# A change to a kernel

A Trainium2 kernel in Tile for eight cores. Each change is traced through the code before it is run; then its result is given, and at the end why.

## The inputs

From the reference program:

~~~python
kernel_name = 'mk_rec_standalone_d1_rec_r8_39ea29'
_drawn_inputs = setup_float32
def setup_float32(seed: int=0):
    np.random.seed(seed)
    _w = jnp.asarray
    def _rec_inputs():
        import jax
        import jax.numpy as jnp
        _rk = jax.random.key(0)
        r_features = jax.random.uniform(jax.random.fold_in(_rk, 1), (512, 2, 5128), jnp.float32, 0.0, 1)
        r_stm = 0.00782532 + 1.00527 * jax.random.normal(jax.random.fold_in(_rk, 2), (512, 2, 1), jnp.float32)
        return (r_features, r_stm)
    r_features, r_stm = _rec_inputs()
    def _L0_rec_setup():
        import jax, jax.numpy as jnp
        import numpy as np
        B, P, NUM_FEATURES, M = (512, 2, 5128, 512)
        key = jax.random.key(0)
        ks = jax.random.split(key, 8)
        return {'features': jax.random.uniform(ks[0], (B, P, NUM_FEATURES), dtype=jnp.float32), 'stm': jax.random.normal(ks[1], (B, P, 1), dtype=jnp.float32), 'W_ft': jax.random.normal(ks[2], (M, NUM_FEATURES), dtype=jnp.float32) * 0.01, 'b_ft': jax.random.normal(ks[3], (M,), dtype=jnp.float32) * 0.01, 'W1': jax.random.normal(ks[4], (32, 2 * M), dtype=jnp.float32) * 0.05, 'b1': jax.random.normal(ks[5], (32,), dtype=jnp.float32) * 0.05, 'W2': jax.random.normal(ks[6], (1, 32), dtype=jnp.float32) * 0.1, 'b2': jax.random.normal(ks[7], (1,), dtype=jnp.float32) * 0.1}
    _L0_rec_all = _L0_rec_setup()
    _L0_rec_in = {k: v for k, v in _L0_rec_all.items() if k in ('W_ft', 'b_ft', 'W1', 'b1', 'W2', 'b2')}
    del _L0_rec_all
    return {'r_features': r_features, 'r_stm': r_stm, 'L0_rec_W_ft': _L0_rec_in['W_ft'], 'L0_rec_b_ft': _L0_rec_in['b_ft'], 'L0_rec_W1': _L0_rec_in['W1'], 'L0_rec_b1': _L0_rec_in['b1'], 'L0_rec_W2': _L0_rec_in['W2'], 'L0_rec_b2': _L0_rec_in['b2']}
def setup_float32(seed=0):
    import zlib
    import numpy as np
    out = dict(_drawn_inputs(seed))
    spreads = {}
    factors = {'L0_rec_b_ft': 2.8}
    for name, (base, spread) in spreads.items():
        noise = np.random.default_rng([zlib.crc32(name.encode()), seed]).standard_normal(out[name].shape)
        drawn = base * np.exp(spread * noise) if base else spread * noise
        out[name] = jnp.asarray(drawn.astype(out[name].dtype))
    for name, factor in factors.items():
        out[name] = (out[name] * factor).astype(out[name].dtype)
    return out
def setup_inputs():
    return {k: jnp.asarray(v).astype(jnp.bfloat16) for k, v in setup_float32(0).items()}
~~~

## The kernel

This version passes the check below.

~~~python
from concourse import bass, mybir
from concourse.libnrt import (
    PhysicalAddress,
    get_dma_mask_from_physical,
    logical_to_physical_core_id,
)
from concourse.masks import make_identity
CHIP = 8
NODE = 128
AX = ("core_a", "core_b", "hbm")
KT = 5
FS = 641
PAIRS = [("A", 4), ("B", 6), ("C", 2)]
STEP = {0: ("s", 1, 0)}
for _j, (_n, _q) in enumerate(PAIRS):
    for _s in range(2):
        STEP[1 + 2 * _j + _s] = (_n, _q, _s)
def input_shard_spec():
    return {
        "L0_rec_W_ft": (None, AX),
        "r_stm": (AX, None, None),
    }
def _mask(src, dst, n):
    free = get_dma_mask_from_physical(src, dst)
    eng = [e for e in range(16) if free >> e & 1][:n]
    return sum(1 << e for e in eng), len(eng)
def kernel(tc, ins, outs):
    nc = tc.nc
    bf = mybir.dt.bfloat16
    f32 = mybir.dt.float32
    A = mybir.AluOpType
    ET = mybir.EngineType
    COPY = mybir.ActivationFunctionType.Copy
    X, W = ins["r_features"], ins["L0_rec_W_ft"]
    Xr = X[:, :, :].rearrange("b p f -> (b p) f")
    out = outs[0]
    with (
        tc.sbuf_pool(name="s", bufs=1) as pool,
        tc.psum_pool(name="ptb", bufs=2) as ptb,
        tc.psum_pool(name="pacc", bufs=3) as pacc,
        tc.psum_pool(name="pone", bufs=1) as pone,
    ):
        wn = pool.tile([128, 4, FS], bf, name="wn")
        xn = [pool.tile([128, 640], bf, name=f"xn{s}") for s in range(3)]
        xp = {n: pool.tile([128, 8, 160], bf, name=f"xp{n}") for n in "BC"}
        xo = pool.tile([128, 4, 160], bf, name="xo")
        xos = pool.tile([128, 4, 160], bf, name="xos")
        wt = pool.tile([128, KT, 512], bf, name="wt")
        xt = {i: pool.tile([128, KT, 128], bf, name=f"xt{i}") for i in (0, 1, 2, 7)}
        xtp = {n: pool.tile([128, KT, 256], bf, name=f"xtp{n}") for n in "BC"}
        part = [pool.tile([128, 512], bf, name=f"part{s}") for s in range(7)]
        slots = ["s"] + [f"{n}{j}" for n, _ in PAIRS for j in range(2)]
        recv = {n: pool.tile([128, 512], bf, name=f"recv{n}") for n in slots}
        sums = {n: pool.tile([128, 512], bf, name=f"sum{n}") for n in ("A", "SA", "B", "SAB")}
        ident = pool.tile([128, 128], bf, name="ident")
        diag = pool.tile([128, 128], bf, name="diag")
        junk = pool.tile([128, 512], bf, name="junk")
        xln = pool.tile([128, 8], bf, name="xln")
        xls = pool.tile([128, 9], bf, name="xls")
        xl9 = pool.tile([9, 128], bf, name="xl9")
        wl9 = pool.tile([9, 512], bf, name="wl9")
        wlr = pool.tile([1, 512], bf, name="wlr")
        stm_c = pool.tile([128, 1], bf, name="stm_c")
        stm_f = pool.tile([128, 1], f32, name="stm_f")
        stm_p = pool.tile([128, 4], bf, name="stm_p")
        stm_pf = pool.tile([128, 4], f32, name="stm_pf")
        w1n = pool.tile([32, 1024], bf, name="w1n")
        w1t = pool.tile([128, 8, 32], bf, name="w1t")
        b1r = pool.tile([1, 32], bf, name="b1r")
        b2r = pool.tile([1, 1], bf, name="b2r")
        w2c = pool.tile([32, 1], bf, name="w2c")
        ones = pool.tile([1, 64], bf, name="ones")
        warm = pool.tile([1, 64], bf, name="warm")
        l1 = [pool.tile([128, 2, 128], bf, name=f"l1{h}") for h in range(2)]
        l2 = pool.tile([32, 64], bf, name="l2")
        res = pool.tile([1, 64], bf, name="res")
        gat = pool.tile([1, 8, 64], bf, name="gat")
        red = [pone.tile([128, 2, 128], f32, name=f"red{h}") for h in range(2)]
        misc = pone.tile([128, 512], f32, name="misc")
        def xor(p, s):
            return (p | s) - (p & s)
        for mb in range(4):
            nc.sync.dma_start(out=wn[:, mb, :], in_=W[128 * mb : 128 * mb + 128, :])
        pid = nc.scalar.partition_id()
        f0 = pid * FS
        nc.scalar.dma_start(out=xn[0][:], in_=Xr[bass.ds(xor(pid, 1) * 128, 128), bass.ds(f0, 640)])
        pair = xor(pid & 6, 4) * 128
        for s in range(2):
            nc.scalar.dma_start(out=xn[1 + s][:], in_=Xr[bass.ds(pair + 128 * s, 128), bass.ds(f0, 640)])
        pid2 = nc.sync.partition_id()
        g0 = pid2 * FS
        def quarter(dst, row, n, i):
            nc.sync.dma_start(
                out=dst[32 * i : 32 * i + 32],
                in_=Xr[bass.ds(row, n), bass.ds(g0 + 160 * i, 160)].rearrange("(j b) c -> b j c", b=32),
            )
        for n, q in PAIRS[1:]:
            row = xor(pid2 & 6, q) * 128
            for i in range(4):
                quarter(xp[n], row, 256, i)
        stm = ins["r_stm"]
        for i in range(4):
            quarter(xo, pid2 * 128, 128, i)
        for i in range(4):
            nc.sync.dma_start(
                out=stm_p[32 * i : 32 * i + 32, :],
                in_=stm[:, :, :].rearrange("b p o -> (b p o)").rearrange("(j b) -> b j", b=32),
            )
        nc.sync.dma_start(out=stm_c[:], in_=stm[:, :, :].rearrange("b p o -> (b p) o"))
        nc.sync.dma_start(out=xln[:], in_=Xr[bass.ds(pid2 * 128, 128), 640 : 8 * FS : FS])
        nc.sync.dma_start(out=w1n[:], in_=ins["L0_rec_W1"][:, :])
        nc.sync.dma_start(out=wl9[8:9, :], in_=ins["L0_rec_b_ft"][:].unsqueeze(0))
        nc.sync.dma_start(out=b1r[:], in_=ins["L0_rec_b1"][:].unsqueeze(0))
        nc.sync.dma_start(out=b2r[:], in_=ins["L0_rec_b2"][:].unsqueeze(0))
        nc.sync.dma_start(out=w2c[:], in_=ins["L0_rec_W2"][:, :].rearrange("o k -> k o"))
        with (
            tc.manual_schedule(engines={ET.PE, ET.DVE, ET.Activation}),
            tc.collective(
                replica_groups=[list(range(8))],
                shared_outs=[r[:] for r in recv.values()] + [gat[:], wl9[0:8, :]],
                sems=9,
            ) as cc,
        ):
            nc.vector.memset(junk[:], 0.0)
            nc.vector.memset(ones[:], 1.0)
            nc.vector.memset(gat[:], 0.0)
            make_identity(nc, ident[:])
            nc.scalar.copy(warm[:], ones[:])
            for w in (512, 512, 512, 512, 256):
                nc.tensor.matmul(misc[:, 0:w], lhsT=junk[:, 0:128], rhs=junk[:, 0:w], start=True, stop=True)
            def transposes(src):
                v = src[:, 0:640].rearrange("p (c k) -> p k c", k=KT)
                t = ptb.tile([128, KT, 128], bf, name="tb")
                for k in range(KT):
                    nc.tensor.transpose(t[:, k, :], v[:, k], ident[:])
                return t
            def dve_xpose(dst, src):
                v = src[:].rearrange("p j (a k) -> p k j a", k=KT)
                for k in range(KT):
                    nc.vector.transpose(dst[:, k, :], v[:, k])
            def lhs(i, k):
                if i in xt:
                    return xt[i][:, k, :]
                s = (i - 3) % 2
                return xtp["B" if i < 5 else "C"][:, k, 128 * s : 128 * s + 128]
            def mm(i):
                a = pacc.tile([128, 512], f32, name="acc")
                for k in range(KT):
                    nc.tensor.matmul(a[:], lhsT=lhs(i, k), rhs=wt[:, k, :], start=k == 0, stop=k == KT - 1)
                return a
            def evac(i, a):
                nc.scalar.copy(part[i][:], a[:])
            def into_red(src, dg, last=False):
                for mb in range(4):
                    nc.tensor.matmul(
                        red[mb // 2][:, mb % 2, :], lhsT=src[:, 128 * mb : 128 * mb + 128], rhs=dg,
                        start=False, stop=last, skip_group_check=True,
                    )
            sem = {n: cc.sems[k] for k, n in enumerate(slots)}
            cnt = {}
            def send(steps):
                for arm in tc.SwitchCoreId([ET.Pool], n=2 * NODE):
                    par = arm.node_id_4 & 1
                    rank = arm.logical % CHIP
                    base = arm.logical % NODE - rank
                    src = arm.pa.phys % NODE
                    for i in steps:
                        n, q, s = STEP[i]
                        if n == "s":
                            to, slot = rank ^ 1, "s"
                        else:
                            to, slot = ((rank & 6) ^ q) + s, f"{n}{rank & 1}"
                        dst = logical_to_physical_core_id(base + to, par, trn_type="TRN2")
                        pa = PhysicalAddress.from_phys(dst)
                        mask, cnt[slot] = _mask(src, dst, 8 if q & 4 else 16)
                        cc.remote_dma(
                            recv[slot][:], part[i][:], remote_sem=sem[slot],
                            pid=pa.pnc, routing_id=pa.rid, dma_engine_mask=mask,
                        )
            def arrived(names):
                for n in names:
                    cc.wait_inc(sem[n], cnt[n], acquire=[recv[n][:]])
            def add(dst, x, y):
                nc.vector.tensor_tensor(dst[:], x[:], y[:], op=A.add)
            for mb in range(4):
                t = transposes(wn[:, mb, :])
                nc.vector.tensor_copy(wt[:, :, 128 * mb : 128 * mb + 128], t[:])
            t = transposes(xn[0])
            nc.vector.tensor_copy(xt[0][:, 0:2], t[:, 0:2])
            nc.scalar.copy(xt[0][:, 2:5], t[:, 2:5])
            t = transposes(xn[1])
            nc.vector.tensor_copy(xt[1][:], t[:])
            a0 = mm(0)
            for mb in range(4):
                nc.tensor.matmul(
                    misc[0:1, 128 * mb : 128 * mb + 128],
                    lhsT=wn[:, mb, 640:641], rhs=ident[:], start=True, stop=True,
                )
            evac(0, a0)
            t = transposes(xn[2])
            nc.vector.tensor_copy(xt[2][:], t[:])
            nc.scalar.copy(wlr[:], misc[0:1, :])
            cc.remote_dma_broadcast_einops(
                wl9[0:8, :], wlr[:], remote_sem=cc.sems[8], repeat="R p f -> S (R p) f"
            )
            dve_xpose(xtp["B"], xp["B"])
            a1 = mm(1)
            evac(1, a1)
            a2 = mm(2)
            evac(2, a2)
            dve_xpose(xtp["C"], xp["C"])
            a3 = mm(3)
            nc.scalar.copy(stm_pf[:], stm_p[:])
            evac(3, a3)
            send([0, 1, 2, 3])
            for j in range(4):
                nc.scalar.activation(xos[:, j, :], xo[:, j, :], COPY, scale=stm_pf[:, j : j + 1])
            a4 = mm(4)
            evac(4, a4)
            dve_xpose(xt[7], xos)
            arrived(("s", "A0", "A1"))
            nc.scalar.copy(stm_f[:], stm_c[:])
            nc.scalar.activation(xls[:, 0:8], xln[:], COPY, scale=stm_f[:, 0:1])
            nc.scalar.copy(xls[:, 8:9], stm_c[:])
            nc.scalar.activation(diag[:], ident[:], COPY, scale=stm_f[:, 0:1])
            add(sums["A"], recv["A0"], recv["A1"])
            add(sums["SA"], sums["A"], recv["s"])
            a5 = mm(5)
            evac(5, a5)
            a6 = mm(6)
            nc.vector.tensor_copy(part[6][:, 0:256], a6[:, 0:256])
            nc.scalar.copy(part[6][:, 256:512], a6[:, 256:512])
            send([4, 5, 6])
            for mb in range(4):
                for k in range(KT):
                    nc.tensor.matmul(
                        red[mb // 2][:, mb % 2, :], lhsT=wt[:, k, 128 * mb : 128 * mb + 128], rhs=xt[7][:, k, :],
                        start=(mb % 2 == 0 and k == 0), stop=False, skip_group_check=True,
                    )
            tl = ptb.tile([9, 128], bf, name="tb")
            nc.tensor.transpose(tl[:], xls[:], ident[:])
            nc.scalar.copy(xl9[:], tl[:])
            wtp = ptb.tile([128, 8, 32], bf, name="tb")
            for c in range(8):
                nc.tensor.transpose(wtp[:, c, :], w1n[:, 128 * c : 128 * c + 128], ident[0:32, 0:32])
            nc.scalar.copy(w1t[:], wtp[:])
            cc.wait_inc(cc.sems[8], 16, acquire=[wl9[0:8, :]])
            arrived(("B0", "B1", "C0", "C1"))
            add(sums["B"], recv["B0"], recv["B1"])
            add(sums["SAB"], sums["SA"], sums["B"])
            into_red(wl9, xl9[:])
            into_red(sums["SAB"], diag[:])
            for h in range(2):
                for n in ("C0", "C1"):
                    for mb in (2 * h, 2 * h + 1):
                        nc.tensor.matmul(
                            red[h][:, mb % 2, :], lhsT=recv[n][:, 128 * mb : 128 * mb + 128], rhs=diag[:],
                            start=False, stop=n == "C1", skip_group_check=True,
                        )
                nc.vector.tensor_scalar(l1[h][:], red[h][:], 0.0, 1.0, op0=A.max, op1=A.min)
            ps2 = misc[0:32, 0:64]
            nc.tensor.matmul(ps2, lhsT=b1r[:], rhs=ones[:], start=True, stop=False)
            for mb in range(4):
                for p in range(2):
                    nc.tensor.matmul(
                        ps2, lhsT=w1t[:, 4 * p + mb, :], rhs=l1[mb // 2][:, mb % 2, p::2],
                        start=False, stop=(mb == 3 and p == 1),
                    )
            nc.vector.tensor_scalar(l2[:], ps2, 0.0, 1.0, op0=A.max, op1=A.min)
            ps3 = pacc.tile([1, 64], f32, name="acc")
            nc.tensor.matmul(ps3[:], lhsT=b2r[:], rhs=ones[:], start=True, stop=False)
            nc.tensor.matmul(ps3[:], lhsT=w2c[:], rhs=l2[:], start=False, stop=True)
            nc.vector.tensor_copy(res[:], ps3[:])
            for arm in tc.SwitchCoreId([ET.Pool], n=2 * NODE):
                par = arm.node_id_4 & 1
                rank = arm.logical % CHIP
                base = arm.logical % NODE - rank
                dst = logical_to_physical_core_id(base, par, trn_type="TRN2")
                pa = PhysicalAddress.from_phys(dst)
                mask, n = _mask(arm.pa.phys % NODE, dst, 16)
                mask &= -mask
                cc.remote_dma(
                    gat[:, rank, :], res[:], remote_sem=cc.sems[7],
                    pid=pa.pnc, routing_id=pa.rid, dma_engine_mask=mask,
                )
            for arm in tc.SwitchCoreId([ET.Pool], n=2 * NODE):
                if arm.logical % CHIP == 0:
                    cc.wait_inc(cc.sems[7], 8, acquire=[gat[:]])
        nc.sync.dma_start(out=out[:, :].rearrange("(x n) o -> x (n o)", x=1), in_=gat[:].rearrange("p r n -> p (r n)"))
~~~

## The check

Each version is built for the chip and then run in the instruction-level simulator with its race detector on. The run must end, and the outputs must be finite and agree with the reference within bounds. A version can fail by a data race, a semaphore race, a deadlock, NaN or inf, wrong values, a read of memory that it has not written, or a refusal by the build. The simulator fills memory that was never written with NaN and refuses most reads of bytes that still belong to an earlier tile. Tile gives a tile its slot at its first write; tiles of one tag take their slots in the order in which the code first writes them, while other ready work may be reordered; a deadlock over slots is found when the kernel is built.

## Change 1, to the kernel above

~~~diff
--- before.py
+++ after.py
@@ -11,10 +11,8 @@
 KT = 5
 FS = 641
 PAIRS = [("A", 4), ("B", 6), ("C", 2)]
-STEP = {0: ("s", 1, 0)}
-for _j, (_n, _q) in enumerate(PAIRS):
-    for _s in range(2):
-        STEP[1 + 2 * _j + _s] = (_n, _q, _s)
+STEP = {2 * _j + _s: (_n, _q, _s) for _j, (_n, _q) in enumerate(PAIRS) for _s in range(2)}
+STEP[6] = ("s", 1, 0)
 def input_shard_spec():
     return {
         "L0_rec_W_ft": (None, AX),
@@ -36,35 +34,37 @@
     out = outs[0]
     with (
         tc.sbuf_pool(name="s", bufs=1) as pool,
-        tc.psum_pool(name="ptb", bufs=2) as ptb,
+        tc.psum_pool(name="ptb", bufs=3) as ptb,
         tc.psum_pool(name="pacc", bufs=3) as pacc,
         tc.psum_pool(name="pone", bufs=1) as pone,
     ):
         wn = pool.tile([128, 4, FS], bf, name="wn")
-        xn = [pool.tile([128, 640], bf, name=f"xn{s}") for s in range(3)]
+        xn = [pool.tile([128, 640], bf, name=f"xn{s}") for s in range(2)]
         xp = {n: pool.tile([128, 8, 160], bf, name=f"xp{n}") for n in "BC"}
+        xb = pool.tile([128, 4, 160], bf, name="xb")
         xo = pool.tile([128, 4, 160], bf, name="xo")
         xos = pool.tile([128, 4, 160], bf, name="xos")
         wt = pool.tile([128, KT, 512], bf, name="wt")
-        xt = {i: pool.tile([128, KT, 128], bf, name=f"xt{i}") for i in (0, 1, 2, 7)}
-        xtp = {n: pool.tile([128, KT, 256], bf, name=f"xtp{n}") for n in "BC"}
-        part = [pool.tile([128, 512], bf, name=f"part{s}") for s in range(7)]
-        slots = ["s"] + [f"{n}{j}" for n, _ in PAIRS for j in range(2)]
-        recv = {n: pool.tile([128, 512], bf, name=f"recv{n}") for n in slots}
-        sums = {n: pool.tile([128, 512], bf, name=f"sum{n}") for n in ("A", "SA", "B", "SAB")}
+        xt = [pool.tile([128, KT, 128], bf, name=f"xt{i}") for i in range(8)]
+        part = [pool.tile([128, 512], bf, name=f"part{s}") for s in range(6)]
+        part += [pool.tile([128, 256], bf, name=f"part6{h}") for h in range(2)]
+        recv = {f"{n}{j}": pool.tile([128, 512], bf, name=f"recv{n}{j}") for n, _ in PAIRS for j in range(2)}
+        recv |= {f"s{h}": pool.tile([128, 256], bf, name=f"recvs{h}") for h in range(2)}
+        slots = list(recv)
+        sums = {n: pool.tile([128, 512], bf, name=f"sum{n}") for n in ("A", "B", "AB", "C", "ABC")}
         ident = pool.tile([128, 128], bf, name="ident")
         diag = pool.tile([128, 128], bf, name="diag")
         junk = pool.tile([128, 512], bf, name="junk")
-        xln = pool.tile([128, 8], bf, name="xln")
-        xls = pool.tile([128, 9], bf, name="xls")
-        xl9 = pool.tile([9, 128], bf, name="xl9")
+        xln = pool.tile([32, 4, 8], bf, name="xln")
+        xls = pool.tile([32, 4, 32], bf, name="xls")
+        xl9 = pool.tile([32, 128], bf, name="xl9")
         wl9 = pool.tile([9, 512], bf, name="wl9")
-        wlr = pool.tile([1, 512], bf, name="wlr")
+        wlr = pool.tile([4, 128], bf, name="wlr")
         stm_c = pool.tile([128, 1], bf, name="stm_c")
         stm_f = pool.tile([128, 1], f32, name="stm_f")
         stm_p = pool.tile([128, 4], bf, name="stm_p")
         stm_pf = pool.tile([128, 4], f32, name="stm_pf")
-        w1n = pool.tile([32, 1024], bf, name="w1n")
+        w1n = pool.tile([128, 8, 32], bf, name="w1n")
         w1t = pool.tile([128, 8, 32], bf, name="w1t")
         b1r = pool.tile([1, 32], bf, name="b1r")
         b2r = pool.tile([1, 1], bf, name="b2r")
@@ -76,40 +76,37 @@
         res = pool.tile([1, 64], bf, name="res")
         gat = pool.tile([1, 8, 64], bf, name="gat")
         red = [pone.tile([128, 2, 128], f32, name=f"red{h}") for h in range(2)]
-        misc = pone.tile([128, 512], f32, name="misc")
         def xor(p, s):
             return (p | s) - (p & s)
         for mb in range(4):
             nc.sync.dma_start(out=wn[:, mb, :], in_=W[128 * mb : 128 * mb + 128, :])
         pid = nc.scalar.partition_id()
         f0 = pid * FS
-        nc.scalar.dma_start(out=xn[0][:], in_=Xr[bass.ds(xor(pid, 1) * 128, 128), bass.ds(f0, 640)])
         pair = xor(pid & 6, 4) * 128
         for s in range(2):
-            nc.scalar.dma_start(out=xn[1 + s][:], in_=Xr[bass.ds(pair + 128 * s, 128), bass.ds(f0, 640)])
+            nc.scalar.dma_start(out=xn[s][:], in_=Xr[bass.ds(pair + 128 * s, 128), bass.ds(f0, 640)])
         pid2 = nc.sync.partition_id()
         g0 = pid2 * FS
-        def quarter(dst, row, n, i):
-            nc.sync.dma_start(
-                out=dst[32 * i : 32 * i + 32],
-                in_=Xr[bass.ds(row, n), bass.ds(g0 + 160 * i, 160)].rearrange("(j b) c -> b j c", b=32),
-            )
+        def quarters(dst, row, n):
+            for i in range(4):
+                nc.sync.dma_start(
+                    out=dst[32 * i : 32 * i + 32],
+                    in_=Xr[bass.ds(row, n), bass.ds(g0 + 160 * i, 160)].rearrange("(j b) c -> b j c", b=32),
+                )
         for n, q in PAIRS[1:]:
-            row = xor(pid2 & 6, q) * 128
-            for i in range(4):
-                quarter(xp[n], row, 256, i)
-        stm = ins["r_stm"]
+            quarters(xp[n], xor(pid2 & 6, q) * 128, 256)
+        quarters(xb, xor(pid2, 1) * 128, 128)
+        quarters(xo, pid2 * 128, 128)
+        stm = ins["r_stm"][:, :, :].rearrange("b p o -> (b p o)")
         for i in range(4):
-            quarter(xo, pid2 * 128, 128, i)
+            nc.sync.dma_start(out=stm_p[32 * i : 32 * i + 32, :], in_=stm.rearrange("(j b) -> b j", b=32))
+        nc.sync.dma_start(out=stm_c[:], in_=stm.unsqueeze(1))
+        for j in range(4):
+            nc.sync.dma_start(out=xln[:, j, :], in_=Xr[bass.ds(pid2 * 128 + 32 * j, 32), 640 : 8 * FS : FS])
+        nc.sync.dma_start(out=wl9[8:9, :], in_=ins["L0_rec_b_ft"][:].unsqueeze(0))
+        w1v = ins["L0_rec_W1"][:, :].rearrange("n (c i a) -> i n c a", i=4, a=32)
         for i in range(4):
-            nc.sync.dma_start(
-                out=stm_p[32 * i : 32 * i + 32, :],
-                in_=stm[:, :, :].rearrange("b p o -> (b p o)").rearrange("(j b) -> b j", b=32),
-            )
-        nc.sync.dma_start(out=stm_c[:], in_=stm[:, :, :].rearrange("b p o -> (b p) o"))
-        nc.sync.dma_start(out=xln[:], in_=Xr[bass.ds(pid2 * 128, 128), 640 : 8 * FS : FS])
-        nc.sync.dma_start(out=w1n[:], in_=ins["L0_rec_W1"][:, :])
-        nc.sync.dma_start(out=wl9[8:9, :], in_=ins["L0_rec_b_ft"][:].unsqueeze(0))
+            nc.sync.dma_start(out=w1n[32 * i : 32 * i + 32], in_=w1v[i])
         nc.sync.dma_start(out=b1r[:], in_=ins["L0_rec_b1"][:].unsqueeze(0))
         nc.sync.dma_start(out=b2r[:], in_=ins["L0_rec_b2"][:].unsqueeze(0))
         nc.sync.dma_start(out=w2c[:], in_=ins["L0_rec_W2"][:, :].rearrange("o k -> k o"))
@@ -118,42 +115,39 @@
             tc.collective(
                 replica_groups=[list(range(8))],
                 shared_outs=[r[:] for r in recv.values()] + [gat[:], wl9[0:8, :]],
-                sems=9,
+                sems=len(slots) + 2,
             ) as cc,
         ):
             nc.vector.memset(junk[:], 0.0)
             nc.vector.memset(ones[:], 1.0)
             nc.vector.memset(gat[:], 0.0)
+            nc.vector.memset(xls[:], 0.0)
             make_identity(nc, ident[:])
             nc.scalar.copy(warm[:], ones[:])
+            idle = pacc.tile([128, 512], f32, name="acc")
             for w in (512, 512, 512, 512, 256):
-                nc.tensor.matmul(misc[:, 0:w], lhsT=junk[:, 0:128], rhs=junk[:, 0:w], start=True, stop=True)
+                nc.tensor.matmul(idle[:, 0:w], lhsT=junk[:, 0:128], rhs=junk[:, 0:w], start=True, stop=True)
             def transposes(src):
                 v = src[:, 0:640].rearrange("p (c k) -> p k c", k=KT)
                 t = ptb.tile([128, KT, 128], bf, name="tb")
                 for k in range(KT):
                     nc.tensor.transpose(t[:, k, :], v[:, k], ident[:])
                 return t
-            def dve_xpose(dst, src):
-                v = src[:].rearrange("p j (a k) -> p k j a", k=KT)
-                for k in range(KT):
-                    nc.vector.transpose(dst[:, k, :], v[:, k])
-            def lhs(i, k):
-                if i in xt:
-                    return xt[i][:, k, :]
-                s = (i - 3) % 2
-                return xtp["B" if i < 5 else "C"][:, k, 128 * s : 128 * s + 128]
-            def mm(i):
+            def dve_xpose(i, src):
+                v = src.rearrange("p j (a k) -> p k j a", k=KT)
+                for k in range(KT):
+                    nc.vector.transpose(xt[i][:, k, :], v[:, k])
+            def mm(i, lo=0, hi=512):
                 a = pacc.tile([128, 512], f32, name="acc")
                 for k in range(KT):
-                    nc.tensor.matmul(a[:], lhsT=lhs(i, k), rhs=wt[:, k, :], start=k == 0, stop=k == KT - 1)
+                    nc.tensor.matmul(
+                        a[:, 0 : hi - lo], lhsT=xt[i][:, k, :], rhs=wt[:, k, lo:hi], start=k == 0, stop=k == KT - 1
+                    )
                 return a
-            def evac(i, a):
-                nc.scalar.copy(part[i][:], a[:])
-            def into_red(src, dg, last=False):
-                for mb in range(4):
-                    nc.tensor.matmul(
-                        red[mb // 2][:, mb % 2, :], lhsT=src[:, 128 * mb : 128 * mb + 128], rhs=dg,
+            def into_red(src, dg, h, last=False):
+                for m in range(2):
+                    nc.tensor.matmul(
+                        red[h][:, m, :], lhsT=src[:, 128 * m : 128 * m + 128], rhs=dg,
                         start=False, stop=last, skip_group_check=True,
                     )
             sem = {n: cc.sems[k] for k, n in enumerate(slots)}
@@ -165,9 +159,9 @@
                     base = arm.logical % NODE - rank
                     src = arm.pa.phys % NODE
                     for i in steps:
-                        n, q, s = STEP[i]
+                        n, q, s = STEP[min(i, 6)]
                         if n == "s":
-                            to, slot = rank ^ 1, "s"
+                            to, slot = rank ^ 1, f"s{i - 6}"
                         else:
                             to, slot = ((rank & 6) ^ q) + s, f"{n}{rank & 1}"
                         dst = logical_to_physical_core_id(base + to, par, trn_type="TRN2")
@@ -177,100 +171,91 @@
                             recv[slot][:], part[i][:], remote_sem=sem[slot],
                             pid=pa.pnc, routing_id=pa.rid, dma_engine_mask=mask,
                         )
-            def arrived(names):
+            def arrived(*names):
                 for n in names:
                     cc.wait_inc(sem[n], cnt[n], acquire=[recv[n][:]])
             def add(dst, x, y):
                 nc.vector.tensor_tensor(dst[:], x[:], y[:], op=A.add)
+            def half_of(src, h):
+                return src[:, 256 * h : 256 * h + 256]
             for mb in range(4):
                 t = transposes(wn[:, mb, :])
                 nc.vector.tensor_copy(wt[:, :, 128 * mb : 128 * mb + 128], t[:])
             t = transposes(xn[0])
-            nc.vector.tensor_copy(xt[0][:, 0:2], t[:, 0:2])
-            nc.scalar.copy(xt[0][:, 2:5], t[:, 2:5])
+            nc.vector.tensor_copy(xt[0][:], t[:])
             t = transposes(xn[1])
-            nc.vector.tensor_copy(xt[1][:], t[:])
-            a0 = mm(0)
-            for mb in range(4):
-                nc.tensor.matmul(
-                    misc[0:1, 128 * mb : 128 * mb + 128],
-                    lhsT=wn[:, mb, 640:641], rhs=ident[:], start=True, stop=True,
-                )
-            evac(0, a0)
-            t = transposes(xn[2])
-            nc.vector.tensor_copy(xt[2][:], t[:])
-            nc.scalar.copy(wlr[:], misc[0:1, :])
+            nc.scalar.copy(xt[1][:], t[:])
+            tw = ptb.tile([4, 128], f32, name="tb")
+            nc.tensor.matmul(tw[:], lhsT=wn[:, :, 640], rhs=ident[:], start=True, stop=True)
+            nc.scalar.copy(wlr[:], tw[:])
             cc.remote_dma_broadcast_einops(
-                wl9[0:8, :], wlr[:], remote_sem=cc.sems[8], repeat="R p f -> S (R p) f"
+                wl9[0:8, :], wlr[:], remote_sem=cc.sems[len(slots)], repeat="R p f -> S R (p f)"
             )
-            dve_xpose(xtp["B"], xp["B"])
-            a1 = mm(1)
-            evac(1, a1)
-            a2 = mm(2)
-            evac(2, a2)
-            dve_xpose(xtp["C"], xp["C"])
-            a3 = mm(3)
+            for i in range(4):
+                a = mm(i)
+                nc.scalar.copy(part[i][:], a[:])
+            for i in range(2, 6):
+                n = "BC"[(i - 2) // 2]
+                s = i % 2
+                dve_xpose(i, xp[n][:, 4 * s : 4 * s + 4, :])
+            send([0, 1, 2, 3])
             nc.scalar.copy(stm_pf[:], stm_p[:])
-            evac(3, a3)
-            send([0, 1, 2, 3])
+            a = mm(4)
+            nc.scalar.copy(part[4][:], a[:])
             for j in range(4):
                 nc.scalar.activation(xos[:, j, :], xo[:, j, :], COPY, scale=stm_pf[:, j : j + 1])
-            a4 = mm(4)
-            evac(4, a4)
-            dve_xpose(xt[7], xos)
-            arrived(("s", "A0", "A1"))
+            dve_xpose(6, xb[:])
             nc.scalar.copy(stm_f[:], stm_c[:])
-            nc.scalar.activation(xls[:, 0:8], xln[:], COPY, scale=stm_f[:, 0:1])
-            nc.scalar.copy(xls[:, 8:9], stm_c[:])
+            a = mm(5)
+            nc.scalar.copy(part[5][:], a[:])
             nc.scalar.activation(diag[:], ident[:], COPY, scale=stm_f[:, 0:1])
+            dve_xpose(7, xos[:])
+            arrived("A0", "A1", "B0", "B1")
             add(sums["A"], recv["A0"], recv["A1"])
-            add(sums["SA"], sums["A"], recv["s"])
-            a5 = mm(5)
-            evac(5, a5)
-            a6 = mm(6)
-            nc.vector.tensor_copy(part[6][:, 0:256], a6[:, 0:256])
-            nc.scalar.copy(part[6][:, 256:512], a6[:, 256:512])
-            send([4, 5, 6])
+            add(sums["B"], recv["B0"], recv["B1"])
+            add(sums["AB"], sums["A"], sums["B"])
+            nc.vector.transpose(w1t[:].rearrange("p c n -> p (c n)"), w1n[:].rearrange("p c n -> p (c n)"))
+            nc.vector.tensor_tensor(
+                xls[:, :, 0:8], xln[:], stm_p[0:32, :].unsqueeze(2).to_broadcast([32, 4, 8]), op=A.mult
+            )
+            nc.vector.tensor_copy(xls[:, :, 8], stm_p[0:32, :])
+            nc.vector.transpose(xl9[:], xls[:].rearrange("b j a -> b (j a)"))
+            for h in range(2):
+                a = mm(6, 256 * h, 256 * h + 256)
+                nc.scalar.copy(part[6 + h][:], a[:, 0:256])
+            send([4, 5, 6, 7])
             for mb in range(4):
                 for k in range(KT):
                     nc.tensor.matmul(
                         red[mb // 2][:, mb % 2, :], lhsT=wt[:, k, 128 * mb : 128 * mb + 128], rhs=xt[7][:, k, :],
                         start=(mb % 2 == 0 and k == 0), stop=False, skip_group_check=True,
                     )
-            tl = ptb.tile([9, 128], bf, name="tb")
-            nc.tensor.transpose(tl[:], xls[:], ident[:])
-            nc.scalar.copy(xl9[:], tl[:])
-            wtp = ptb.tile([128, 8, 32], bf, name="tb")
-            for c in range(8):
-                nc.tensor.transpose(wtp[:, c, :], w1n[:, 128 * c : 128 * c + 128], ident[0:32, 0:32])
-            nc.scalar.copy(w1t[:], wtp[:])
-            cc.wait_inc(cc.sems[8], 16, acquire=[wl9[0:8, :]])
-            arrived(("B0", "B1", "C0", "C1"))
-            add(sums["B"], recv["B0"], recv["B1"])
-            add(sums["SAB"], sums["SA"], sums["B"])
-            into_red(wl9, xl9[:])
-            into_red(sums["SAB"], diag[:])
-            for h in range(2):
-                for n in ("C0", "C1"):
-                    for mb in (2 * h, 2 * h + 1):
-                        nc.tensor.matmul(
-                            red[h][:, mb % 2, :], lhsT=recv[n][:, 128 * mb : 128 * mb + 128], rhs=diag[:],
-                            start=False, stop=n == "C1", skip_group_check=True,
-                        )
+            cc.wait_inc(cc.sems[len(slots)], 16, acquire=[wl9[0:8, :]])
+            arrived("C0", "C1", "s0", "s1")
+            add(sums["C"], recv["C0"], recv["C1"])
+            add(sums["ABC"], sums["AB"], sums["C"])
+            for h in range(2):
+                into_red(half_of(wl9, h), xl9[0:9, :], h)
+            for h in range(2):
+                into_red(half_of(sums["ABC"], h), diag[:], h)
+            ps2t = pacc.tile([128, 512], f32, name="acc")
+            ps2 = ps2t[0:32, 0:64]
+            nc.tensor.matmul(ps2, lhsT=b1r[:], rhs=ones[:], start=True, stop=False)
+            for h in range(2):
+                into_red(recv[f"s{h}"], diag[:], h, True)
                 nc.vector.tensor_scalar(l1[h][:], red[h][:], 0.0, 1.0, op0=A.max, op1=A.min)
-            ps2 = misc[0:32, 0:64]
-            nc.tensor.matmul(ps2, lhsT=b1r[:], rhs=ones[:], start=True, stop=False)
             for mb in range(4):
                 for p in range(2):
                     nc.tensor.matmul(
                         ps2, lhsT=w1t[:, 4 * p + mb, :], rhs=l1[mb // 2][:, mb % 2, p::2],
                         start=False, stop=(mb == 3 and p == 1),
                     )
+            ps3t = pacc.tile([128, 512], f32, name="acc")
+            ps3 = ps3t[0:1, 0:64]
+            nc.tensor.matmul(ps3, lhsT=b2r[:], rhs=ones[:], start=True, stop=False)
             nc.vector.tensor_scalar(l2[:], ps2, 0.0, 1.0, op0=A.max, op1=A.min)
-            ps3 = pacc.tile([1, 64], f32, name="acc")
-            nc.tensor.matmul(ps3[:], lhsT=b2r[:], rhs=ones[:], start=True, stop=False)
-            nc.tensor.matmul(ps3[:], lhsT=w2c[:], rhs=l2[:], start=False, stop=True)
-            nc.vector.tensor_copy(res[:], ps3[:])
+            nc.tensor.matmul(ps3, lhsT=w2c[:], rhs=l2[:], start=False, stop=True)
+            nc.vector.tensor_copy(res[:], ps3)
             for arm in tc.SwitchCoreId([ET.Pool], n=2 * NODE):
                 par = arm.node_id_4 & 1
                 rank = arm.logical % CHIP
@@ -280,10 +265,10 @@
                 mask, n = _mask(arm.pa.phys % NODE, dst, 16)
                 mask &= -mask
                 cc.remote_dma(
-                    gat[:, rank, :], res[:], remote_sem=cc.sems[7],
+                    gat[:, rank, :], res[:], remote_sem=cc.sems[len(slots) + 1],
                     pid=pa.pnc, routing_id=pa.rid, dma_engine_mask=mask,
                 )
             for arm in tc.SwitchCoreId([ET.Pool], n=2 * NODE):
                 if arm.logical % CHIP == 0:
-                    cc.wait_inc(cc.sems[7], 8, acquire=[gat[:]])
+                    cc.wait_inc(cc.sems[len(slots) + 1], 8, acquire=[gat[:]])
         nc.sync.dma_start(out=out[:, :].rearrange("(x n) o -> x (n o)", x=1), in_=gat[:].rearrange("p r n -> p (r n)"))
~~~

### Trace

1. Hunks in order.
   - STEP: 0..5 become A0, A1, B0, B1, C0, C1, and 6 becomes the "s" step.
   - Pools: `ptb` goes from 2 to 3 buffers and `misc` goes. `xn` has 2 tiles, `xb` is new, and `xt` is a list of 8 tiles replacing `xt`/`xtp`. `part` is 6 full tiles plus 2 halves, and `recv` gains `s0`, `s1`. `xln`, `xls`, `xl9`, `wlr` and `w1n` change shape.
   - Loads: partner block through `quarters(xb, ...)`, `xln` in four pieces, `w1n` in four blocks.
   - Collective: `sems=len(slots) + 2`, `xls` zeroed, warm-up into an "acc" tile.
   - Helpers: `dve_xpose(i, src)`, `mm(i, lo, hi)`, `into_red(src, dg, h, last)`.
   - send/arrived: slot `s{i - 6}`, variadic names.
   - Body: transposes for `xt[0]`, `xt[1]`; `tw`; a loop of four `mm`; a loop of four `dve_xpose`; then send, `mm(4)`, `mm(5)`, DVE transposes for `xl9` and `w1t`, halves of step 6, and the tail.

2. PSUM space. `ptb` takes 3 banks: a [128, 5, 128] bf16 tile is 1280 bytes, within one 2 KiB bank. `pacc` takes 3. `red0` and `red1` are 1024 bytes each, padded to a bank, so 2. The sum is 8 of 8 banks. It fits.

3. Semaphores. `slots` is A0, A1, B0, B1, C0, C1, s0, s1, which is 8, plus 2 makes 10. Index 8 is the broadcast and index 9 is the gather, used as `cc.sems[len(slots)]` and `cc.sems[len(slots) + 1]`. There is no overlap. In `send`, i=6 gives STEP[6] with slot s0 and i=7 gives STEP[min(7,6)] with slot s1; `part[6]` and `part[7]` are [128, 256], as are `recvs0` and `recvs1`. `cnt` for A and B slots is set by `send([0, 1, 2, 3])`, ahead of `arrived("A0", "A1", "B0", "B1")` in the trace; C and s are set by the second send, ahead of their wait. Neither name is missing.

4. Who writes `xt[i]` before `mm(i)` reads it?
   - `nc.vector.tensor_copy(xt[0][:], t[:])` writes 0.
   - `nc.scalar.copy(xt[1][:], t[:])` writes 1.
   - `for i in range(4): a = mm(i)` comes next. Trips i=0 and i=1 read `xt[0]` and `xt[1]`, both written.
   - Trip i=2 issues `lhsT=xt[2][:, k, :]` for k=0..4. The writers of `xt[2]` must be found.

5. Writers of `xt[2]` and `xt[3]`: `xn` holds only two tiles, and no PE transpose targets index 2. The only writer is `dve_xpose(i, xp[n][:, 4 * s : 4 * s + 4, :])` under `for i in range(2, 6)`. That loop stands after the four-trip `mm` loop. Its trips are i=2 (B, s=0), i=3 (B, s=1), i=4 (C, s=0) and i=5 (C, s=1). So `mm(2)` and `mm(3)` come before the writes of their stationary operands.

6. Can anything move the writes ahead? Dependencies are built from the access history in the order in which the code issues instructions, so the read in `mm(2)` finds no earlier write, and the later `nc.vector.transpose(xt[2][:, k, :], ...)` becomes a write after that read. PE, DVE and Activation are also under `tc.manual_schedule(...)`. The recorded order is thus read first, write second. Before the change, `dve_xpose(xtp["B"], xp["B"])` stood ahead of `a3 = mm(3)`, and `xt[2]` had its copy ahead of `a2 = mm(2)`.

7. Could `xt[2]` hold earlier bytes? It is a tile of a bufs=1 pool with its own name `xt2`, written nowhere before. A tile takes its slot at its first write, so the read at `mm(2)` meets a tile that has no data at all. The memory is NaN-filled, and the matmul would read unwritten bytes on every core and every schedule. Had the read been let through, `part[2]` would carry NaN to `recvB0`/`recvB1` and on into `red`; the read itself is the earlier event.

8. Remaining `xt` uses. `mm(4)` and `mm(5)` follow the loop that writes 4 and 5. `dve_xpose(6, xb[:])` precedes `mm(6, ...)`, and `dve_xpose(7, xos[:])` precedes the `red` matmuls. Only 2 and 3 are wrong.

9. `w1n` layout. Partition 32i+n, column (c, a) holds W1[n, 128c+32i+a]. A DVE transpose works on 32x32 blocks, as the Trainium skill's VectorE page on its transpose paths states, so output partition 32i+a, column 32c+n gets that value, which is `w1t[m, c, n]` for m=32i+a. This is the layout the final matmul needs.

10. `xls` path. `xls[b, j, a]` holds features in a=0..7, stm in a=8, and zeros elsewhere from `memset(xls[:], 0.0)`. Block j transposed gives `xl9[a, 32j+b]`, and `xl9[0:9, :]` matches `wl9` with 9 rows. All operands start at partition 0. The values agree with the former tensor.

11. `tw`: `lhsT=wn[:, :, 640]` is [128, 4], and the identity as rhs gives [4, 128] in f32, inside one bank. Flattened as (p f) it is 512 values, one row of `wl9` per rank. How the einops helper expands this is not printed; its shapes agree.

12. "acc" rotation. `idle`, then `mm(0)`, `mm(1)`, `mm(2)`, on 3 buffers: `mm(2)` takes the slot of `idle`, whose writers are the earlier PE matmuls. `ps2t` and `ps3t` come after all evacuations, so two live tiles fit in three slots.

13. `red` groups. `start` is set at mb=0 and mb=2 for k=0 only, one per bank. By the Trainium skill's PSUM page, that flag clears the bits of the bank, and later columns in it overwrite on first touch. `into_red` adds with `start=False`. `red` is read only after `into_red(recv[f"s{h}"], diag[:], h, True)`. The sum set is A+B+C+s+own+tail, complete.

14. Weighing. The certain fault is `mm(2)` reading `xt[2]` before any instruction has written it, with `mm(3)` the same. NaN further on would be its consequence, and nothing else found comes sooner. The forecast is that the check stops on a read of memory never written; a smaller chance is that the build itself rejects the unwritten tile, or that it shows up as NaN.

Verdict before the run: it reads memory that it has not written, or goes out of bounds (chance of passing: 3 in 100).

### Result

The version read memory that it had not written, or went out of bounds.

~~~text
concourse.bass_interp.WorkerFailure: Worker process crashed during simulation: 1 (exit code 1), 2 (exit code 1), 3 (exit code 1), 4 (exit code 1), 5 (exit code 1), 7 (exit code 1), 8 (exit code 1)
Worker 1 raised RuntimeError: Attempt to read data for sbuf tensor xt2_117 (id: 17) accessed memory that's uninitialized
(The other workers' errors are in this exception's `raised`, and on stderr.)
~~~

## Trying a fix

Steps 4 to 7 found this: xt2_117 in worker 1's message is tile `xt2`, read as `lhsT=xt[2][:, k, :]` by `mm(2)` before `dve_xpose(2, ...)`; `xt[3]` repeats it. The repair is the transpose loop placed ahead of the matmul loop.

~~~diff
--- before.py
+++ after.py
@@ -192,11 +192,11 @@
                 wl9[0:8, :], wlr[:], remote_sem=cc.sems[len(slots)], repeat="R p f -> S R (p f)"
             )
-            for i in range(4):
-                a = mm(i)
-                nc.scalar.copy(part[i][:], a[:])
             for i in range(2, 6):
                 n = "BC"[(i - 2) // 2]
                 s = i % 2
                 dve_xpose(i, xp[n][:, 4 * s : 4 * s + 4, :])
+            for i in range(4):
+                a = mm(i)
+                nc.scalar.copy(part[i][:], a[:])
             send([0, 1, 2, 3])
             nc.scalar.copy(stm_pf[:], stm_p[:])
~~~

Every `mm(i)` now follows the writer of `xt[i]`, so Tile records write before read. The moved transposes need only the loads of `xp`, so no wait cycle arises, and no tile or semaphore count changes. What remains is a fault the early stop hid: the broadcast pattern "R p f -> S R (p f)" from a four-partition source, or the changed bf16 summation order. Both look sound, so a pass is likely. Chance of passing: 85 in 100.

The patched version passed the check.

The pass confirms that the read before the write was the only fault the check saw; the patched version was not run on a chip. The patch cures it: `mm(2)` and `mm(3)` now have producers to wait for. It gives up no part of the change, and the order within each engine's own instructions is as before. Calling `dve_xpose(i, ...)` inside the `mm` loop, ahead of trips 2 and 3, is another place.

## Why change 1 failed

The rule that decides the case: a read waits only for writes that the code issued before it, and a later write is ordered after that read. It comes from the order of the code, and the message bears it out. Before the change, the copy into `xt[2]` preceded `a2 = mm(2)`, and `dve_xpose(xtp["B"], xp["B"])` preceded `a3 = mm(3)`.

A chip would be harmed (not run): nothing there refuses the read, so `part[2]` and `part[3]` would be products of stale SBUF bytes, sent to the cores that sum B0 and B1.

The trace in hindsight. The forecast was right, and by the true cause, found in steps 4 to 7. Recounted: 3 + 3 + 2 = 8 banks, 8 + 2 = 10 semaphores, 4 × 128 = 512 values in `tw`; all hold. The result settles step 14's doubt about where the fault shows: the build accepted the program, and the simulator stopped at the read, before NaN could spread. Step 11 left the expansion inside the einops helper open, as its lines are not printed; the patched version keeps that call unchanged and passed with it. The trace named no second fault, and the run of the patched version showed none.

To carry over. When a change regroups interleaved calls into loops over an index, list for each trip the line that writes the indexed tile and check that it stands before the trip that reads it, above all where the index ranges of the two loops overlap only in part.
